# A change to a kernel

A Trainium2 kernel in raw Bass. Each change is traced through the code before it is run; then its result is given, and at the end why.

## The inputs

From the reference program:

~~~python
kernel_name = 'mk_vit_tower_d1_tok_img1024_r4_e47d9e'
~~~

The reference program's inputs, by name, type and shape:

~~~text
x: float32 [64, 3, 96, 96]
L0_tok_cls_token: float32 [1, 1, 256]
L0_tok_cls_pos_embedding: float32 [1, 1, 256]
L0_tok_ln1_g: float32 [768]
L0_tok_ln1_b: float32 [768]
L0_tok_W: float32 [768, 256]
L0_tok_bias: float32 [256]
L0_tok_ln2_g: float32 [256]
L0_tok_ln2_b: float32 [256]
L0_attn_Wqkv: float32 [256, 768]
L0_attn_bqkv: float32 [768]
L0_attn_Wout: float32 [256, 256]
L0_attn_bout: float32 [256]
L0_ffn_W1: float32 [1024, 256]
L0_ffn_b1: float32 [1024]
L0_ffn_W2: float32 [256, 1024]
L0_ffn_b2: float32 [256]
~~~

## The kernel

This version passes the check below. Parts that the changes do not touch are left out, as marked.

~~~python
from contextlib import ExitStack
import numpy as np
import concourse.bass as bass
from concourse import mybir
ALU = mybir.AluOpType
ACT = mybir.ActivationFunctionType
AX = mybir.AxisListType
F32 = mybir.dt.float32
BF16 = mybir.dt.bfloat16
B, CH, IMG, PS = 64, 3, 96, 16
HP = IMG // PS
TOK = HP * HP + 1
D = 256
NH, HD = 16, 16
F = 1024
PD = CH * PS * PS
KP = PD // 128
NT = B * TOK // 128
RL = B * TOK - 128 * NT
COLS = B * TOK
NP = B // 2
PW = 2 * TOK
K3 = 3 * TOK
SPAN = 64 + TOK
V3 = 3 * TOK
VW = HD + 1
HC = NH // 2
VROW = 2 * HC * VW
LAG = 9
HB = LAG - 2
# ... lines 31 to 48 left out
    hot = row[:, None] % TOK == np.arange(TOK)[None, :]
# ... lines 50 to 58 left out
FTAB = 128 + NH + 2 + 2 + 2 + TOK + D
NTAB = FTAB + 2 * (NT + 1) * HD
# ... lines 61 to 70 left out
def vit_block(nc, a, out):
    with ExitStack() as ctx:
# ... lines 73 to 76 left out
        tab = sb("tab", [128, NTAB])
        ident = tab[:, 0:128]
        vmask_o, pmask_o = 128, 128 + NH
        taken_o = pmask_o + 2
        patch_o, cls_o, hot_o, pe_o = taken_o + 2, taken_o + 3, taken_o + 4, taken_o + 4 + TOK
        cos_o, sin_o = FTAB, FTAB + (NT + 1) * HD
        w_in = sb("w_in", [128, KP, D])
        byp = sb("byp", [128, 2 * KP + 2])
        b1n, g1, b_v = byp[:, 0:KP], byp[:, KP:2 * KP], byp[:, 2 * KP:2 * KP + 2]
        wide = sb("wide", [128, 2 * D + F])
        g2, fb1, fb2 = wide[:, 0:D], wide[:, D:D + F], wide[:, D + F:2 * D + F]
        w_qk = sb("w_qk", [128, 2, 2 * D])
        w_v = sb("w_v", [128, 2, D])
        w_o = sb("w_o", [128, 2, D])
        w1t = sb("w1t", [128, 2, F], BF16)
        w2t = sb("w2t", [128, 8, D], BF16)
        pos_rows = sb("pos_rows", [K3, 5 * D], BF16)
        PE_ROWS, C_ROWS, QK_ROWS, O_ROWS = (0, D), (D, 2 * D), (2 * D, 4 * D), (4 * D, 5 * D)
        hot = sb("hot", [K3, COLS], BF16)
        onesf = sb("onesf", [128, 128])
        ones_c = sb("ones_c", [128, 1])
        nhalf = sb("nhalf", [128, 1])
# ... lines 99 to 107 left out
        qkT = sb("qkT", [128, 6, COLS])
        vsc = nc.dram_tensor("vsc", (COLS + 16, VROW), F32, kind="Internal").ap()
        def carve(region, layout):
            at, made = 0, []
# ... lines 112 to 125 left out
        w_raw, offs, brow, bhi, bres, bmid = carve(early, [
            ([KP, D], F32), ([7 * D], F32), ([2 * D], F32), ([5 * D], BF16), ([5 * D], F32), ([5 * D], BF16)])
        cls0, cls1, b2n, bfix, qko = (offs[0:K3, a * D:b * D] for a, b in ((0, 1), (1, 2), (2, 3), (3, 4), (4, 7)))
# ... lines 129 to 133 left out
        later = carve(pix[:, GPX:NT * PD], 2 * [
            ([NH, 64], F32), ([HC, 2, TOK], F32), ([NH], F32), ([NH], F32), ([2, 128], BF16), ([D], F32)]
            + 4 * [([D], F32)] + 4 * [([2, 2, HC * VW], F32)])
        pr, pT, mx, rec, nT, ob = zip(later[:6], later[6:12])
# ... lines 138 to 151 stand in the diff
        ).split()
        S = {n: sem(n) for n in names}
        ld_x = [sem(f"ld_x{t}") for t in range(NT + 1)]
        def cols(canvas, t, n):
            return canvas[:, :, bass.ds(128 * t, n)]
        def spread_row(v, n, parts=128):
            return bass.AP(v.tensor, v.offset, [[0, parts], [1, n]])
# ... lines 159 to 167 left out
        hnT = [sb(f"hnT{u}", [128, 2, 128]) for u in range(HB)]
        vt = two("vt", [128, 2, HC, VW])
# ... lines 170 to 172 left out
        def rows(t):
            return RL if isinstance(t, int) and t == NT else 128
        def war(eng, s, t, behind=2):
            if not isinstance(t, int) or t >= behind:
                eng.wait_ge(S[s], t - behind + 1)
        def apart(eng, s, n):
            eng.wait_ge(s, n)
            eng.sem_inc(S["apart"], 1)
        ps_xT = bass.AP(ps, 0, [[4096, 128], [128, KP], [1, 128]])
        def ps_y(u):
            return ps[:, 2 + u, 0:D]
# ... lines 184 to 198 stand in the diff
            return (PW * p + PW - 1) // 128 + 1
        ps_z = ps[:, 0, 0:D]
        ps_nT = ps[:, 1, 0:D].rearrange("p (k c) -> p k c", k=2)
        ps_f = bass.AP(ps, 1024, [[4096, 128], [1, F]])
# ... lines 203 to 206 left out
        @block.sync
        def _(sp):
            def load_x(t):
                n = rows(t)
# ... lines 211 to 225 stand in the diff
                sp.wait_ge(S["v_evac"], t + 1)
                sp.dma_start(vsc[128 * t:128 * t + n, :], vt[t % 2][0:n, :, :, :].rearrange("p e g c -> p (e g c)")
                             ).then_inc(S[f"v_stored{t % 2}"], 16)
            def load_values(p):
                if p < 4:
                    sp.wait_ge(S["v_zero"], p + 1)
                else:
                    sp.wait_ge(S["o_ready"], p - 3)
                for e in range(2):
# ... lines 235 to 241 stand in the diff
                store_values(t)
            sp.wait_ge(S["v_stored0"], 16 * (NT // 2))
            sp.wait_ge(S["v_stored1"], 16 * (NT // 2))
            for p in range(4):
                load_values(p)
            store_values(NT)
            sp.wait_ge(S["v_stored0"], 16 * (NT // 2 + 1))
# ... lines 249 to 251 left out
            for t in range(NT + 1):
                sp.wait_ge(S["e_out"], t + 1)
                n = rows(t)
                sp.dma_start(flat_out[128 * t:128 * t + n, :], ob[t % 2][0:n, :]).then_inc(S[f"stored{t % 2}"], 16)
            sp.wait_ge(S["stored0"], 16 * (NT // 2 + 1))
# ... lines 257 to 269 stand in the diff
                    mm = pe.matmul(ps[0:K3, 7, 0:D], bass.AP(byp, 2 * KP + k, [[2 * KP + 2, 128], [0, K3]]),
                                   w_o[:, k, :], start=(k == 0), stop=(k == 1))
                mm.then_inc(S["orow"], 1)
            def add_rows(dst, t, which, only=False):
                a0, a1 = which
                return pe.matmul(dst, hot[:, bass.ds(128 * t, rows(t))], pos_rows[:, a0:a1], start=only, stop=True)
            def turn_pixels(t):
                pe.wait_ge(S["x_norm"], t + 1)
                war(pe, "x_evac", t, 1)
                n = rows(t)
                for k in range(KP):
                    mm = pe.transpose(ps_xT[:, k, 0:n], xn[t % 2][0:n, 128 * k:128 * k + 128], ident[0:n, 0:n])
                mm.then_inc(S["x_turned"], 1)
            def patch_product(t):
# ... lines 284 to 297 stand in the diff
            def value_product(t):
                pe.wait_ge(S["h_canvas"], min(t + HB - 1, NT + 1))
                war(pe, "v_evac", t, 1)
                if t == 0:
                    pe.wait_ge(S["ld_v"], 16)
                n = rows(t)
                for k in range(2):
                    mm = pe.matmul(ps_v[0:n, :], hnT[t % HB][:, k, 0:n], w_v[:, k, :], start=(k == 0), stop=(k == 1))
                mm.then_inc(S["v_ready"], 1)
            def turn_h(t):
                pe.wait_ge(S["h_norm"], t + 1)
                war(pe, "h_canvas", t, 1)
                war(pe, "v_evac", t, HB)
                n = rows(t)
                for k in range(2):
                    mm = pe.transpose(ps_hT[:, k, 0:n], hn[t % 2][0:n, 128 * k:128 * k + 128], ident[0:n, 0:n])
# ... lines 314 to 327 stand in the diff
                n = rows(t)
                for k in range(4):
                    mm = pe.transpose(ps_qkT[:, k, 0:n], qa[t % 2][0:n, 128 * k:128 * k + 128], ident[0:n, 0:n])
                mm.then_inc(S["qk_turned"], 1)
            def weight_total():
# ... lines 333 to 338 stand in the diff
                if live(s - LAG - 2, NT + 1):
                    turn_qk(s - LAG - 2)
                if live(s - 1, NT + 1):
                    if s == 15:
                        weight_total()
                    patch_product(s - 1)
                if live(s, NT + 1):
                    turn_pixels(s)
                if live(s - LAG, NT + 1):
                    qk_product(s - LAG)
# ... lines 349 to 357 stand in the diff
                war(pe, "s_sub", p, 1)
                for c in range(2):
                    for r in range(4):
                        for i in range(2):
                            at0 = PW * p + TOK * i
                            rhs = bass.AP(qkT, qkT[32 * r:32 * r + 32, 2 + c, at0:at0 + TOK].offset,
                                          [[6 * COLS, 32], [2 * COLS, 2], [1, TOK]])
                            dst = ps[64 * i:64 * i + TOK, r, 2 * TOK * c:2 * TOK * c + 2 * TOK]
                            mm = pe.matmul(dst.rearrange("p (e t) -> p e t", e=2),
                                           qkT[32 * r:32 * r + 32, c, at0:at0 + TOK], rhs, start=True, stop=True)
                mm.then_inc(S["s_ready"], 1)
            def turn_probs(p, b):
                pe.wait_ge(S["s_exp"], p + 1)
                war(pe, f"p_evac{b}", p, 1)
                for g in range(4):
                    at0 = 2 * 64 * (4 * (b - 4) + g)
                    flat = pr[p % 2][0:SPAN, :, :].rearrange("p h t -> p (h t)")
# ... lines 375 to 421 stand in the diff
            pe.wait_ge(S["w_done"], 2)
            def out_product(t):
                pe.wait_ge(S["o_canvas"], min(NP, (128 * t + 127) // PW + 1))
                war(pe, "r_sum", t, 1)
# ... lines 426 to 428 left out
                add_rows(ps_z[0:n, :], t, O_ROWS).then_inc(S["z_ready"], 1)
            def turn_n(t):
# ... lines 431 to 433 left out
                for k in range(2):
                    mm = pe.transpose(ps_nT[:, k, 0:n], hn[t % 2][0:n, 128 * k:128 * k + 128], ident[0:n, 0:n])
                mm.then_inc(S["n_turned"], 1)
            def up(t):
# ... lines 438 to 440 left out
                for j in range(2):
                    for k in range(2):
                        mm = pe.matmul(ps_f[0:n, 512 * j:512 * j + 512], nT[t % 2][:, k, 0:n],
                                       w1t[:, k, 512 * j:512 * j + 512], start=(k == 0), stop=(k == 1))
                mm.then_inc(S["f_ready"], 1)
            def turn_hidden(t):
# ... lines 447 to 449 left out
                for k in range(8):
                    mm = pe.transpose(ps_n2T[:, k, 0:n], hd[t % 3][0:n, 128 * k:128 * k + 128], ident[0:n, 0:n])
                mm.then_inc(S["f_turned"], 1)
            def down(t):
# ... lines 454 to 456 left out
                for k in range(8):
                    mm = pe.matmul(ps_e(t % 2)[0:n, :], n2T[t % 2][:, k, 0:n], w2t[:, k, :], start=(k == 0),
                                   stop=(k == 7))
                mm.then_inc(S["e_ready"], 1)
# ... lines 461 to 471 left out
            attention_step(NP + 1)
            ffn_step(0)
            attention_step(NP + 2)
            for s in range(1, NT + 8):
# ... lines 476 to 486 stand in the diff
                v.wait_ge(ld_x[t], 16)
                n = rows(t)
                for j in range(2):
                    v.bn_stats(st[t % 2][0:n, j, :], ximg[0:n, t, PD // 2 * j:PD // 2 * (j + 1)]
                               ).then_inc(S["x_stat"], 1)
            def pixel_mean(t):
                v.wait_ge(S["x_stat"], 2 * t + 2)
                war(v, "x_nmr", t)
                n = rows(t)
                v.bn_aggr(mv[t % 2][0:n, 0, :], st[t % 2][0:n, 0:2, :]).then_inc(S["x_aggr"], 1)
            def pixel_var(t):
                v.wait_ge(S["x_aggr"], t + 1)
                war(v, "x_norm", t)
                n = rows(t)
                v.tensor_scalar(rs[t % 2][0:n, 0:1], mv[t % 2][0:n, 0, 1:2], EPS, None, ALU.add
                                ).then_inc(S["x_var"], 1)
            def y_stats(t):
                v.wait_ge(S["y_ready"], t + 1)
                n = rows(t)
                v.bn_stats(st[t % 2][0:n, 2, :], ps_y(t % 2)[0:n, :]).then_inc(S["y_stat"], 1)
# ... lines 507 to 519 left out
            def h_first(t):
# ... lines 521 to 524 left out
                v.scalar_tensor_tensor(out=h[0:n, t, :], in0=ymid[t % 2][0:n, :], scalar=rs[t % 2][0:n, 1:2],
                                       in1=ps_pos[0:n, :], op0=ALU.mult, op1=ALU.add).then_inc(S["h_ready"], 1)
# ... lines 527 to 540 left out
            def tcol(o):
                return tab[0:K3, o:o + 1]
            def leave_out(out, part, less, src):
                return v.scalar_tensor_tensor(out=out, in0=part, scalar=tcol(taken_o + less), in1=src,
                                              op0=ALU.mult, op1=ALU.add)
            qo, py = slice(2 * D, 5 * D), slice(0, 2 * D)
# ... lines 547 to 590 stand in the diff
                v.wait_ge(S["w_sc"], 1)
                v.reciprocal(wrc[:, :], wsc[:, :]).then_inc(S["w_rc"], 1)
            def patch_step(s):
                if live(s - 3, NT + 1):
                    h_mean(s - 3)
                if live(s - LAG - 1, NT + 1):
                    rotate_cos(s - LAG - 1)
                if live(s - 3, NT + 1):
                    h_var(s - 3)
                if live(s - LAG - 1, NT + 1):
                    rotate_sin(s - LAG - 1)
                if live(s - 2, NT + 1):
                    y_stats(s - 2)
                if s == 16:
                    weight_scales()
                if live(s + 1, NT + 1):
                    pixel_stats(s + 1)
                if live(s - 2, NT + 1):
                    y_mean(s - 2)
                if live(s + 1, NT + 1):
                    pixel_mean(s + 1)
                if live(s - 2, NT + 1):
                    y_var(s - 2)
                if live(s + 1, NT + 1):
                    pixel_var(s + 1)
                if live(s - 2, NT + 1):
# ... lines 617 to 627 stand in the diff
                v.tensor_reduce(mx[u][0:SPAN, :].rearrange("p (r h) -> p r h", r=4), ps_s, AX.X, ALU.max
                                ).then_inc(S["s_max"], 1)
                v.wait_ge(S["s_max"], p + 1)
                war(v, "p_turned5", p)
                v.tensor_tensor(pr[u][0:SPAN, :, 0:TOK].rearrange("p (r h) t -> p r h t", r=4), ps_s,
                                mx[u][0:SPAN, :].rearrange("p (r h) -> p r h", r=4).unsqueeze(3)
                                .to_broadcast([SPAN, 4, 4, TOK]), ALU.subtract).then_inc(S["s_sub"], 1)
            def normalise(p):
                u = p % 2
# ... lines 637 to 644 stand in the diff
            def attention_step(s):
                if live(s - 3, NP):
                    normalise(s - 3)
                if live(s, NP):
# ... lines 649 to 652 left out
            v.wait_ge(S["qk_rot"], NT + 1)
            v.memset(ps[:, 6, 0:NH * VW], 1.0).then_inc(S["a_init"], 1)
            attention_step(1)
            v.wait_ge(S["qk_canvas"], NT + 1)
            v.memset(ps[:, 7, 0:NH * VW], 1.0).then_inc(S["a_init"], 1)
            for s in range(2, NP + 3):
                attention_step(s)
            def residual(t):
                v.wait_ge(S["z_ready"], t + 1)
                n = rows(t)
                v.tensor_tensor(h[0:n, t, :], ps_z[0:n, :], h[0:n, t, :], ALU.add).then_inc(S["r_sum"], 1)
# ... lines 664 to 682 left out
            def step_size(x, c, t):
                v.wait_ge(S[f"{x}_amax"], t + 1)
                n = rows(t)
                v.tensor_scalar(sc[t % 8][0:n, c + 1:c + 2], sc[t % 8][0:n, c:c + 1], EPS, 1.0 / QB, ALU.max,
                                ALU.mult).then_inc(S[f"{x}_xs"], 1)
            def steps_per_unit(x, c, t):
                v.wait_ge(S[f"{x}_xs"], t + 1)
# ... lines 690 to 695 stand in the diff
                n = rows(t)
                v.scalar_tensor_tensor(out=hd[t % 3][0:n, :], in0=ps_f[0:n, :], scalar=sc[t % 8][0:n, 3:4],
                                       in1=fb1[0:n, :], op0=ALU.mult, op1=ALU.add).then_inc(S["f_sum"], 1)
            def finish(t):
# ... lines 700 to 706 left out
                v.scalar_tensor_tensor(out=ob[u][0:n, :], in0=ps_e(u)[0:n, :], scalar=sc[t % 8][0:n, 7:8],
                                       in1=h[0:n, t, :], op0=ALU.mult, op1=ALU.add).then_inc(S["e_out"], 1)
# ... lines 709 to 732 left out
                    step_size("r", 0, s - 2)
            for s in range(NT + 10):
                ffn_step(s)
# ... lines 736 to 746 stand in the diff
                act.wait_ge(S["x_nmr"], t + 1)
                war(act, "x_turned", t)
                n = rows(t)
                act.activation(xn[t % 2][0:n, :], ximg[0:n, t, :], ACT.Identity, bias=nmr[t % 2][0:n, 0:1],
                               scale=rs[t % 2][0:n, 0:1]).then_inc(S["x_norm"], 1)
            def pixels_out(t):
                act.wait_ge(S["x_turned"], t + 1)
                war(act, "y_ready", t)
                n = rows(t)
                act.activation(xT[t % 2][:, :, 0:n], ps_xT[:, :, 0:n], ACT.Copy).then_inc(S["x_evac"], 1)
            def h_normal(t):
# ... lines 758 to 760 left out
                act.activation(hn[t % 2][0:n, :], h[0:n, t, :], ACT.Identity, bias=nmr[t % 2][0:n, 1:2],
                               scale=rs[t % 2][0:n, 2:3]).then_inc(S["h_norm"], 1)
            def h_out(t):
# ... lines 764 to 766 left out
                act.activation(hnT[t % HB][:, :, 0:n], ps_hT[:, :, 0:n], ACT.Copy).then_inc(S["h_canvas"], 1)
            def values_out(t):
                act.wait_ge(S["v_ready"], t + 1)
                act.wait_ge(S["h_turned"], min(t + HB, NT + 1))
# ... lines 771 to 778 left out
            def qk_out(t):
                act.wait_ge(S["qk_turned"], t + 1)
                if t == 0:
                    act.wait_ge(S["b_done"], 2)
                n = rows(t)
                at0 = 128 * t
                act.activation(qkT[:, 0:2, at0:at0 + n], ps_qkT[:, 0:2, 0:n], ACT.Copy)
                for e in range(2):
                    ins = act.activation(qkT[:, 2 + 2 * e:4 + 2 * e, at0:at0 + n], ps_qkT[:, 2:4, 0:n], ACT.Copy,
                                         scale=tab[:, pmask_o + e:pmask_o + e + 1])
                ins.then_inc(S["qk_canvas"], 1)
            def patch_step(s):
                if live(s, NT + 1):
                    pixels_normal(s)
                if live(s - 4, NT + 1):
                    h_out(s - 4)
                if live(s - LAG - 1, NT + 1):
                    values_out(s - LAG - 1)
                if live(s - 3, NT + 1):
                    h_normal(s - 3)
                if live(s - LAG - 2, NT + 1):
                    qk_out(s - LAG - 2)
# ... lines 801 to 835 stand in the diff
                g0 = 4 * (b - 4)
                act.activation(pT[p % 2][0:SPAN, g0:g0 + 4, :, :], ps_pT(b), ACT.Copy).then_inc(S[f"p_evac{b}"], 1)
            def exponentials(p):
                act.wait_ge(S["s_sub"], p + 1)
                x = pr[p % 2][0:SPAN, :, 0:TOK]
# ... lines 841 to 848 stand in the diff
                if live(s, NP):
                    exponentials(s)
            attention_step(0)
            patch_step(NT + LAG + 2)
# ... lines 853 to 856 left out
            def tokens_rounded(t):
                act.wait_ge(S["r_rc"], t + 1)
                n = rows(t)
                act.activation(hn[t % 2][0:n, :], hn[t % 2][0:n, :], ACT.Identity, bias=magic[0:n, :],
                               scale=sc[t % 8][0:n, 2:3]).then_inc(S["r_rnd"], 1)
# ... lines 862 to 871 left out
            def hidden_rounded(t):
                act.wait_ge(S["f_rc"], t + 1)
                n = rows(t)
                act.activation(hd[t % 3][0:n, :], hd[t % 3][0:n, :], ACT.Identity, bias=magic[0:n, :],
                               scale=sc[t % 8][0:n, 6:7]).then_inc(S["f_rnd"], 1)
# ... lines 877 to 891 left out
                if live(s - 3, NT + 1):
                    hidden_out(s - 3)
            for s in range(NT + 4):
# ... lines 895 to 901 stand in the diff
                pool.tensor_tensor(rs[u][0:n, i:i + 1], rs[u][0:n, i:i + 1], nhalf[0:n, :], ALU.pow
                                   ).then_inc(S[done], 1)
            def add_rotated(t):
                u = t % 2
                pool.wait_ge(S["qk_rot"], t + 1)
                n = rows(t)
                pool.tensor_tensor(qa[u][0:n, :], qa[u][0:n, :], qb[u][0:n, :], ALU.add).then_inc(S["qk_sum"], 1)
            def shift(i, c, t, ready, done):
                pool.wait_ge(S[ready], t + 1)
                n = rows(t)
                pool.tensor_scalar(nmr[t % 2][0:n, i:i + 1], mv[t % 2][0:n, c, 0:1], rs[t % 2][0:n, c:c + 1], -1.0,
                                   ALU.mult, ALU.mult).then_inc(S[done], 1)
            def patch_step(s):
                if live(s - 3, NT + 1):
                    inverse_root(2, s - 3, (s - 3) % 2, "h_var", "h_rstd")
                    shift(1, 2, s - 3, "h_rstd", "h_nmr")
                if live(s - LAG - 1, NT + 1):
                    add_rotated(s - LAG - 1)
                if live(s - 2, NT + 1):
                    inverse_root(1, s - 2, s % 2, "y_var", "y_rstd")
# ... lines 922 to 944 stand in the diff
            def ternary(i, wf, wt):
                pool.wait_ge(S["w_rc"], 1)
                pool.tensor_scalar(wf[:, :, :], wf[:, :, :], wrc[:, i:i + 1], MAGIC, ALU.mult, ALU.add
                                   ).then_inc(S["w_q"], 1)
                pool.wait_ge(S["w_q"], 2 * i + 1)
                pool.tensor_scalar(wf[:, :, :], wf[:, :, :], -MAGIC, 1.0, ALU.add, ALU.mult).then_inc(S["w_q"], 1)
# ... lines 951 to 954 left out
            pool.wait_ge(S["ld_wide"], 16)
            def add_down_offset(t):
                pool.wait_ge(S["r_norm"], t + 1)
                n = rows(t)
                pool.tensor_tensor(h[0:n, t, :], h[0:n, t, :], fb2[0:n, :], ALU.add).then_inc(S["r_bias"], 1)
            def token_shift(t):
# ... lines 961 to 963 left out
                pool.tensor_scalar(nms[t % 2][0:n, :], mv[t % 2][0:n, 3, 0:1], rs[t % 2][0:n, 3:4], -1.0,
                                   ALU.mult, ALU.mult).then_inc(S["r_nmr"], 1)
# ... lines 966 to 1030 left out
~~~

## The check

Each version is built for the chip and then run in the instruction-level simulator with its race detector on. The run must end, and the outputs must be finite and agree with the reference within bounds. A version can fail by a data race, a semaphore race, a deadlock, NaN or inf, wrong values, a read of memory that it has not written, or a refusal by the build. The simulator fills memory that was never written with NaN and refuses most reads of bytes that still belong to an earlier tile.

## Change 1, to the kernel above

~~~diff
--- before.py
+++ after.py
@@ -138,14 +138,14 @@
         at, vb = later[12:16], later[16:20]
         ps = ctx.enter_context(nc.psum_tensor("ps", [128, 8, 512], F32))
         names = (
-            "apart ld_tab ld_rot ld_w ld_byp ld_offs ld_wide ld_qk ld_v ld_o ld_f1 ld_f2 "
+            "apart ld_tab ld_pe ld_rot ld_w0 ld_w1 ld_byp ld_offs ld_rows ld_g2 ld_wide ld_qk ld_v ld_o ld_f1 ld_f2 "
             "cset crow bmix b_hi b_res b_mid b_done wg_done hot_done "
             "x_stat x_aggr x_var x_rstd x_nmr x_norm x_turned x_evac y_ready pos_ready y_stat y_aggr y_var y_rstd y_mid h_ready "
             "h_stat h_aggr h_var h_rstd h_nmr h_norm h_turned h_canvas qk_ready qk_rot qk_sum qk_turned qk_canvas "
             "w_abs w_tot w_sc w_rc w_q w_done "
             "orow v_ready v_evac v_ones v_stored0 v_stored1 v_zero p_zero vb0 vb1 vb2 vb3 "
             "a_init s_ready s_max s_sub s_exp p_turned4 p_turned5 p_evac4 p_evac5 "
-            "o_ready o_rec o_norm o_turned4 o_turned5 o_canvas4 o_canvas "
+            "o_ready o_rec o_norm o_turned o_canvas "
             "m_set z_ready r_sum r_stat r_aggr r_var r_rstd r_nmr r_norm r_amax r_xs r_rc r_dsc r_rnd r_bias n_turned "
             "n_evac f_ready f_sum f_gelu f_amax f_xs f_rc f_dsc f_rnd f_turned f_evac e_ready e_out "
             "stored0 stored1"
@@ -184,15 +184,18 @@
         ps_pos = ps[:, 4, 0:D]
         ps_hT = ps[:, 5, 0:D].rearrange("p (k c) -> p k c", k=2)
         ps_v = ps[:, 5, D:2 * D]
-        ps_qk = ps[:, 6, :]
+        def qk_bank(t):
+            return 3 if t > NT - LAG + 1 and t % 2 else 6
+        def ps_qk(t):
+            return ps[:, qk_bank(t), :]
         ps_qkT = ps[:, 7, :].rearrange("p (k c) -> p k c", k=4)
         ps_s = bass.AP(ps, 0, [[4096, SPAN], [512, 4], [TOK, 4], [1, TOK]])
         ps_w = ps[:, 2, D:D + 2]
-        O_AT = 4 * SPAN
+        O_AT = NH * VW
         def ps_pT(b):
             return bass.AP(ps, 512 * b, [[4096, SPAN], [SPAN, 4], [64, 2], [1, TOK]])
-        def ps_aT(b):
-            return bass.AP(ps, 512 * b + O_AT, [[4096, 128], [64, 2], [1, TOK]])
+        def ps_aT(u):
+            return bass.AP(ps, 512 * (6 + u) + O_AT, [[4096, 128], [SPAN, 2], [64, 2], [1, TOK]])
         def ps_o(u):
             return ps[0:SPAN, 6 + u, 0:NH * VW].rearrange("p (h c) -> p h c", c=VW)
         def tiles_of(p):
@@ -211,15 +214,28 @@
                 sp.dma_start(ximg[0:n, t, :], a["x"][128 * t:128 * t + n, :]).then_inc(ld_x[t], 16)
             w_rows = a["W"].rearrange("(k p) n -> p k n", p=128)
             load_x(0)
-            sp.dma_start(w_raw[:, 0:3, :], w_rows[:, 0:3, :]).then_inc(S["ld_w"], 16)
-            sp.dma_start(offs[0:48, :], spread_row(a["offsets"], 7 * D, 48)).then_inc(S["ld_offs"], 16)
+            sp.dma_start(w_raw[:, 0:3, :], w_rows[:, 0:3, :]).then_inc(S["ld_w0"], 16)
+            sp.dma_start(w_raw[:, 3:6, :], w_rows[:, 3:6, :]).then_inc(S["ld_w1"], 16)
             load_x(1)
+            load_x(2)
+            sp.wait_ge(S["ld_offs"], 16)
+            load_x(3)
+            sp.dma_start(offs[:, 4 * D:7 * D], spread_row(a["offsets"][4 * D:7 * D], 3 * D, 128)).then_inc(S["ld_rows"], 16)
+            sp.dma_start(w_o[:], a["Wo"].rearrange("(k p) n -> p k n", p=128)).then_inc(S["ld_o"], 16)
+            sp.wait_ge(S["x_norm"], 1)
+            load_x(4)
             sp.dma_start(w_qk[:], a["Wqk"].rearrange("(k p) n -> p k n", p=128)).then_inc(S["ld_qk"], 16)
-            load_x(2)
-            sp.dma_start(w_o[:], a["Wo"].rearrange("(k p) n -> p k n", p=128)).then_inc(S["ld_o"], 16)
-            load_x(3)
+            sp.wait_ge(S["x_norm"], 2)
+            load_x(5)
             sp.dma_start(w_v[:], a["Wv"].rearrange("(k p) n -> p k n", p=128)).then_inc(S["ld_v"], 16)
-            for t in range(4, NT + 1):
+            sp.wait_ge(S["x_norm"], 3)
+            load_x(6)
+            sp.dma_start(tab[:, FTAB:NTAB], a["table"][:, FTAB:NTAB]).then_inc(S["ld_rot"], 16)
+            sp.wait_ge(S["x_norm"], 4)
+            load_x(7)
+            sp.dma_start(wide[:, D:2 * D + F], spread_row(a["rows"][D:2 * D + F], D + F)).then_inc(S["ld_wide"], 16)
+            for t in range(8, NT + 1):
+                sp.wait_ge(S["x_norm"], t - 3)
                 load_x(t)
             def store_values(t):
                 n = 128 if t < NT else RL + 16
@@ -235,7 +251,6 @@
                     src = bass.AP(vsc.tensor, PW * p * VROW + e * HC * VW,
                                   [[VROW, 48], [TOK * VROW, 2], [1, HC * VW]])
                     sp.dma_start(vb[p % 4][64 * e:64 * e + 48, :, e, :], src).then_inc(S[f"vb{p % 4}"], 16)
-            sp.wait_ge(S["x_norm"], 6)
             sp.dma_start(w1[:], a["W1"].rearrange("(k p) n -> p k n", p=128)).then_inc(S["ld_f1"], 16)
             sp.dma_start(w2[:], a["W2"].rearrange("(k p) n -> p k n", p=128)).then_inc(S["ld_f2"], 16)
             for t in range(NT):
@@ -257,13 +272,15 @@
             sp.wait_ge(S["stored1"], 16 * (NT // 2))
         @block.tensor
         def _(pe):
-            pe.wait_ge(S["ld_w"], 32)
-            pe.wait_ge(S["ld_byp"], 16)
-            for k in range(KP):
-                mm = pe.matmul(ps[0:K3, 6, 0:D], bass.AP(byp, k, [[2 * KP + 2, 128], [0, K3]]), w_raw[:, k, :],
-                               start=(k == 0), stop=(k == KP - 1))
-            mm.then_inc(S["crow"], 1)
-            pe.wait_ge(S["ld_tab"], 16)
+            def patch_offset():
+                pe.wait_ge(S["ld_w0"], 16)
+                pe.wait_ge(S["ld_byp"], 16)
+                for k in range(KP):
+                    if k == 3:
+                        pe.wait_ge(S["ld_w1"], 16)
+                    mm = pe.matmul(ps[0:K3, 6, 0:D], bass.AP(byp, k, [[2 * KP + 2, 128], [0, K3]]), w_raw[:, k, :],
+                                   start=(k == 0), stop=(k == KP - 1))
+                mm.then_inc(S["crow"], 1)
             def out_offset():
                 pe.wait_ge(S["ld_o"], 16)
                 for k in range(2):
@@ -284,14 +301,16 @@
                 pe.wait_ge(S["x_evac"], t + 1)
                 war(pe, "y_mid", t)
                 if t == 0:
-                    pe.wait_ge(S["wg_done"], 1)
+                    pe.wait_ge(S["wg_done"], 2)
                 n, dst = rows(t), ps_y(t % 2)
                 for k in range(KP):
                     pe.matmul(dst[0:n, :], xT[t % 2][:, k, 0:n], w_in[:, k, :], start=(k == 0), stop=False)
-                if t == 0:
-                    pe.wait_ge(S["hot_done"], 1)
-                    pe.wait_ge(S["b_done"], 1)
-                add_rows(dst[0:n, :], t, C_ROWS).then_inc(S["y_ready"], 1)
+                if t >= 2:
+                    product_offset(t)
+            def product_offset(t):
+                if t >= 2:
+                    pe.wait_ge(S["hot_done"], min(t, 16))
+                add_rows(ps_y(t % 2)[0:rows(t), :], t, C_ROWS).then_inc(S["y_ready"], 1)
             def position_rows(t):
                 war(pe, "h_ready", t, 1)
                 add_rows(ps_pos[0:rows(t), :], t, PE_ROWS, only=True).then_inc(S["pos_ready"], 1)
@@ -314,14 +333,16 @@
                 mm.then_inc(S["h_turned"], 1)
             def qk_product(t):
                 pe.wait_ge(S["h_canvas"], t + 1)
-                war(pe, "qk_rot", t, 1)
+                war(pe, "qk_rot", t, 2 if t > NT - LAG + 1 else 1)
                 if t == 0:
                     pe.wait_ge(S["ld_qk"], 16)
                     pe.wait_ge(S["b_done"], 2)
-                n = rows(t)
+                if qk_bank(t) == 3:
+                    pe.wait_ge(S["y_mid"], NT)
+                n, dst = rows(t), ps_qk(t)
                 for k in range(2):
-                    pe.matmul(ps_qk[0:n, :], hnT[t % HB][:, k, 0:n], w_qk[:, k, :], start=(k == 0), stop=False)
-                add_rows(ps_qk[0:n, :], t, QK_ROWS).then_inc(S["qk_ready"], 1)
+                    pe.matmul(dst[0:n, :], hnT[t % HB][:, k, 0:n], w_qk[:, k, :], start=(k == 0), stop=False)
+                add_rows(dst[0:n, :], t, QK_ROWS).then_inc(S["qk_ready"], 1)
             def turn_qk(t):
                 pe.wait_ge(S["qk_sum"], t + 1)
                 war(pe, "qk_canvas", t, 1)
@@ -333,6 +354,13 @@
                 pe.wait_ge(S["w_abs"], 2)
                 pe.wait_ge(S["y_mid"], 13)
                 pe.matmul(ps_w, onesf[:, :], wabs[:, :], start=True, stop=True).then_inc(S["w_tot"], 1)
+            def early_step(s):
+                turn_pixels(s)
+                patch_product(s - 1)
+                if s == 5:
+                    out_offset()
+                position_rows(s - 2)
+                turn_h(s - 3)
             def patch_step(s):
                 if live(s - 2, NT + 1):
                     position_rows(s - 2)
@@ -349,9 +377,24 @@
                     value_product(s - LAG)
                 if live(s - 3, NT + 1):
                     turn_h(s - 3)
-                if s == 0:
-                    out_offset()
-            for s in range(NT + LAG + 1):
+            pe.wait_ge(S["cset"], 1)
+            for i in range(13):
+                pe.matmul(ps[:, 7, 0:128], onesf[:, :], onesf[:, :], start=True, stop=True)
+            patch_offset()
+            pe.wait_ge(S["ld_tab"], 16)
+            turn_pixels(0)
+            patch_product(0)
+            turn_pixels(1)
+            patch_product(1)
+            turn_pixels(2)
+            pe.wait_ge(S["hot_done"], 1)
+            pe.wait_ge(S["b_done"], 1)
+            product_offset(0)
+            product_offset(1)
+            position_rows(0)
+            for s in range(3, LAG):
+                early_step(s)
+            for s in range(LAG, NT + LAG + 1):
                 patch_step(s)
             def scores(p):
                 pe.wait_ge(S["qk_canvas"], tiles_of(p))
@@ -375,47 +418,48 @@
                     mm = pe.transpose(ps[0:SPAN, b, SPAN * g:SPAN * g + SPAN], flat[:, at0:at0 + SPAN],
                                       ident[0:SPAN, 0:SPAN])
                 mm.then_inc(S[f"p_turned{b}"], 1)
-            def turn_out(p, b):
+            def turn_out(p):
                 pe.wait_ge(S["o_norm"], p + 1)
-                pe.wait_ge(S[f"p_evac{b}"], min(p + 2, NP))
-                war(pe, "o_canvas4" if b == 4 else "o_canvas", p, 1)
-                m = b - 4
-                pe.transpose(ps[:, b, O_AT:O_AT + SPAN], at[p % 4][0:SPAN, 128 * m:128 * m + 128],
-                             ident[0:SPAN, 0:SPAN]).then_inc(S[f"o_turned{b}"], 1)
+                for m in range(2):
+                    at0 = O_AT + SPAN * m
+                    mm = pe.transpose(ps[:, 6 + p % 2, at0:at0 + SPAN], at[p % 4][0:SPAN, 128 * m:128 * m + 128],
+                                      ident[0:SPAN, 0:SPAN])
+                mm.then_inc(S["o_turned"], 1)
             def keep_warm(p):
-                war(pe, "o_norm", p)
-                pe.matmul(ps[:, 6 + p % 2, NH * VW:512], onesf[:, :], tab[:, 0:512 - NH * VW], start=True, stop=True)
+                pe.matmul(ps[:, 6 + p % 2, O_AT:512], onesf[:, :], tab[:, 0:512 - O_AT], start=True, stop=True)
             def attend(p):
+                war(pe, "o_canvas", p)
+                if p < 2:
+                    pe.wait_ge(S["a_init"], p + 1)
                 keep_warm(p)
                 pe.wait_ge(S["p_evac4"], p + 1)
                 pe.wait_ge(S["p_evac5"], p + 1)
                 pe.wait_ge(S[f"vb{p % 4}"], 32 * (p // 4 + 1))
                 for g in range(HC):
                     for i in range(2):
-                        rhs = vb[p % 4][0:SPAN, i, :, VW * g:VW * g + VW]
+                        rhs = vb[p % 4][:, i, :, VW * g:VW * g + VW]
                         dst = ps[64 * i:64 * i + TOK, 6 + p % 2, 2 * VW * g:2 * VW * g + 2 * VW]
-                        mm = pe.matmul(dst.rearrange("p (e c) -> p e c", e=2), pT[p % 2][0:SPAN, g, i, :], rhs,
+                        mm = pe.matmul(dst.rearrange("p (e c) -> p e c", e=2), pT[p % 2][:, g, i, :], rhs,
                                        start=True, stop=True)
                 mm.then_inc(S["o_ready"], 1)
             def attention_step(s):
                 if live(s, NP):
                     scores(s)
                 if live(s - 3, NP):
-                    turn_out(s - 3, 5)
-                    turn_out(s - 3, 4)
+                    turn_out(s - 3)
                 if live(s - 2, NP):
                     attend(s - 2)
                 if live(s - 1, NP):
                     turn_probs(s - 1, 4)
                     turn_probs(s - 1, 5)
             pe.wait_ge(S["y_mid"], NT + 1)
+            pe.wait_ge(S["qk_rot"], NT)
             attention_step(0)
             patch_step(NT + LAG + 1)
             pe.wait_ge(S["h_ready"], NT + 1)
             pe.wait_ge(S["v_evac"], NT + 1)
             attention_step(1)
             patch_step(NT + LAG + 2)
-            pe.wait_ge(S["a_init"], 2)
             for s in range(2, NP + 1):
                 attention_step(s)
             pe.wait_ge(S["ld_o"], 16)
@@ -476,11 +520,11 @@
                 ffn_step(s)
         @block.vector
         def _(v):
-            v.memset(onesf[:, :], 1.0)
+            v.memset(onesf[:, :], 1.0).then_inc(S["cset"], 1)
+            v.memset(nhalf[:, :], -0.5).then_inc(S["cset"], 1)
             v.memset(ones_c[:, :], 1.0)
             v.memset(less_magic[:, :], -MAGIC)
             v.memset(magic[:, :], MAGIC).then_inc(S["m_set"], 1)
-            v.memset(nhalf[:, :], -0.5).then_inc(S["cset"], 1)
             def htile(t):
                 return h[:, :, :].rearrange("p t d -> p (t d)")[:, bass.ds(D * t, D)]
             def pixel_stats(t):
@@ -547,44 +591,54 @@
             pixel_stats(0)
             pixel_mean(0)
             pixel_var(0)
+            v.wait_ge(S["ld_byp"], 16)
+            for half in range(2):
+                v.wait_ge(S[f"ld_w{half}"], 16)
+                for k in range(3 * half, 3 * half + 3):
+                    ins = v.tensor_scalar(w_in[:, k, :], w_raw[:, k, :], g1[:, k:k + 1], None, ALU.mult)
+                ins.then_inc(S["wg_done"], 1)
+            pixel_stats(1)
+            pixel_mean(1)
+            pixel_var(1)
             v.wait_ge(S["ld_tab"], 16)
-            v.wait_ge(S["ld_offs"], 32)
+            v.wait_ge(S["ld_offs"], 16)
             v.tensor_tensor(cls0, cls0, cls1, ALU.add).then_inc(S["bmix"], 1)
+            v.wait_ge(S["ld_pe"], 16)
             v.scalar_tensor_tensor(out=b2n, in0=b2n, scalar=tcol(patch_o), in1=tab[0:K3, pe_o:pe_o + D],
+                                   op0=ALU.mult, op1=ALU.add).then_inc(S["bmix"], 1)
+            v.wait_ge(S["bmix"], 2)
+            v.scalar_tensor_tensor(out=brow[0:K3, 0:D], in0=cls0, scalar=tcol(cls_o), in1=b2n,
                                    op0=ALU.mult, op1=ALU.add).then_inc(S["bmix"], 1)
             v.wait_ge(S["crow"], 1)
             v.tensor_tensor(bfix, ps[0:K3, 6, 0:D], bfix, ALU.add).then_inc(S["bmix"], 1)
-            v.wait_ge(S["bmix"], 2)
-            v.scalar_tensor_tensor(out=brow[0:K3, 0:D], in0=cls0, scalar=tcol(cls_o), in1=b2n,
-                                   op0=ALU.mult, op1=ALU.add).then_inc(S["bmix"], 1)
-            v.wait_ge(S["bmix"], 3)
+            v.wait_ge(S["bmix"], 4)
             v.tensor_scalar(brow[0:K3, D:2 * D], bfix, tcol(patch_o), None, ALU.mult).then_inc(S["bmix"], 1)
+            pixel_stats(2)
+            pixel_mean(2)
+            pixel_var(2)
             v.wait_ge(S["b_hi"], 1)
             leave_out(bres[0:K3, py], bhi[0:K3, py], 0, brow[0:K3, :]).then_inc(S["b_res"], 1)
             v.wait_ge(S["b_mid"], 1)
             leave_out(pos_rows[:, py], bmid[0:K3, py], 1, bres[0:K3, py]).then_inc(S["b_done"], 1)
-            v.wait_ge(S["orow"], 1)
-            v.tensor_tensor(qko[:, 2 * D:3 * D], ps[0:K3, 7, 0:D], qko[:, 2 * D:3 * D], ALU.add).then_inc(S["bmix"], 1)
-            v.wait_ge(S["b_hi"], 2)
-            leave_out(bres[0:K3, qo], bhi[0:K3, qo], 0, qko).then_inc(S["b_res"], 1)
             nh = 2 * NH
             def rotate_cos(t):
                 u = t % 2
                 v.wait_ge(S["qk_ready"], t + 1)
                 war(v, "qk_turned", t)
                 n = rows(t)
+                if t == 0:
+                    v.wait_ge(S["ld_rot"], 16)
                 cosb = bass.AP(tab, cos_o + HD * t, [[NTAB, n], [0, nh], [1, HD]])
                 v.tensor_tensor(qa[u][0:n, :].rearrange("p (h d) -> p h d", d=HD),
-                                ps_qk[0:n, :].rearrange("p (h d) -> p h d", d=HD), cosb, ALU.mult)
+                                ps_qk(t)[0:n, :].rearrange("p (h d) -> p h d", d=HD), cosb, ALU.mult)
             def rotate_sin(t):
                 u = t % 2
                 n = rows(t)
                 sinb = bass.AP(tab, sin_o + HD * t, [[NTAB, n], [0, nh], [HD // 2, 2], [1, HD // 2]])
-                turned = bass.AP(ps, 6 * 512 + 1, [[4096, n], [HD, nh], [-1, 2], [2, HD // 2]])
+                turned = bass.AP(ps, qk_bank(t) * 512 + 1, [[4096, n], [HD, nh], [-1, 2], [2, HD // 2]])
                 v.tensor_tensor(qb[u][0:n, :].rearrange("p (h a i) -> p h a i", a=2, i=HD // 2), turned, sinb,
                                 ALU.mult).then_inc(S["qk_rot"], 1)
-            v.wait_ge(S["ld_wide"], 16)
-            v.wait_ge(S["ld_rot"], 16)
+            v.wait_ge(S["ld_g2"], 16)
             def weight_scales():
                 v.wait_ge(S["w_tot"], 1)
                 v.tensor_scalar(wsc[:, :], ps_w, 1.0 / NW, EPS, ALU.mult, ALU.max).then_inc(S["w_sc"], 1)
@@ -617,11 +671,18 @@
                     y_centre(s - 2)
                     h_first(s - 2)
                     h_stats(s - 2)
-            patch_step(0)
-            v.wait_ge(S["b_mid"], 2)
-            leave_out(pos_rows[:, qo], bmid[0:K3, qo], 1, bres[0:K3, qo]).then_inc(S["b_done"], 1)
-            for s in range(1, NT + LAG + 1):
+            for s in range(2, NT + LAG + 1):
                 patch_step(s)
+                if s == 5:
+                    v.wait_ge(S["ld_rows"], 16)
+                    v.wait_ge(S["orow"], 1)
+                    v.tensor_tensor(qko[:, 2 * D:3 * D], ps[0:K3, 7, 0:D], qko[:, 2 * D:3 * D], ALU.add).then_inc(S["bmix"], 1)
+                if s == 6:
+                    v.wait_ge(S["b_hi"], 2)
+                    leave_out(bres[0:K3, qo], bhi[0:K3, qo], 0, qko).then_inc(S["b_res"], 1)
+                if s == 8:
+                    v.wait_ge(S["b_mid"], 2)
+                    leave_out(pos_rows[:, qo], bmid[0:K3, qo], 1, bres[0:K3, qo]).then_inc(S["b_done"], 1)
             def soften(p):
                 u = p % 2
                 v.wait_ge(S["s_ready"], p + 1)
@@ -637,8 +698,7 @@
                 v.wait_ge(S["o_ready"], p + 1)
                 v.reciprocal(rec[u][0:SPAN, :].unsqueeze(2), ps_o(u)[:, :, HD:VW]).then_inc(S["o_rec"], 1)
                 v.wait_ge(S["o_rec"], p + 1)
-                war(v, "o_turned4", p, 4)
-                war(v, "o_turned5", p, 4)
+                war(v, "o_turned", p, 4)
                 v.tensor_tensor(at[p % 4][0:SPAN, :].rearrange("p (h c) -> p h c", c=HD), ps_o(u)[:, :, 0:HD],
                                 rec[u][0:SPAN, :].unsqueeze(2).to_broadcast([SPAN, NH, HD]), ALU.mult
                                 ).then_inc(S["o_norm"], 1)
@@ -690,6 +750,8 @@
                 n = rows(t)
                 v.reciprocal(sc[t % 8][0:n, c + 2:c + 3], sc[t % 8][0:n, c + 1:c + 2]).then_inc(S[f"{x}_rc"], 1)
             def hidden_sum(t):
+                if t == 0:
+                    v.wait_ge(S["ld_wide"], 16)
                 v.wait_ge(S["f_ready"], t + 1)
                 v.wait_ge(S["r_dsc"], t + 1)
                 war(v, "f_turned", t, 3)
@@ -736,11 +798,10 @@
         @block.scalar
         def _(act):
             act.dma_start(byp[:], a["by_partition"]).then_inc(S["ld_byp"], 16)
-            act.dma_start(tab[:, 0:FTAB], a["table"][:, 0:FTAB]).then_inc(S["ld_tab"], 16)
-            act.dma_start(w_raw[:, 3:6, :], a["W"].rearrange("(k p) n -> p k n", p=128)[:, 3:6, :]).then_inc(S["ld_w"], 16)
-            act.dma_start(offs[48:112, :], spread_row(a["offsets"], 7 * D, 64)).then_inc(S["ld_offs"], 16)
-            act.dma_start(wide[:, :], spread_row(a["rows"], 2 * D + F)).then_inc(S["ld_wide"], 16)
-            act.dma_start(tab[:, FTAB:NTAB], a["table"][:, FTAB:NTAB]).then_inc(S["ld_rot"], 16)
+            act.dma_start(tab[:, 0:pe_o], a["table"][:, 0:pe_o]).then_inc(S["ld_tab"], 16)
+            act.dma_start(offs[0:K3, 0:4 * D], spread_row(a["offsets"][0:4 * D], 4 * D, K3)).then_inc(S["ld_offs"], 16)
+            act.dma_start(tab[:, pe_o:FTAB], a["table"][:, pe_o:FTAB]).then_inc(S["ld_pe"], 16)
+            act.dma_start(wide[:, 0:D], spread_row(a["rows"][0:D], D)).then_inc(S["ld_g2"], 16)
             act.preload_act_table(ACT.Exp)
             def pixels_normal(t):
                 act.wait_ge(ld_x[t], 16)
@@ -801,35 +862,35 @@
                 if live(s, NT + 1):
                     pixels_out(s)
             pixels_normal(0)
-            act.wait_ge(S["ld_w"], 32)
-            act.wait_ge(S["ld_byp"], 16)
-            for k in range(KP):
-                ins = act.activation(w_in[:, k, :], w_raw[:, k, :], ACT.Copy, scale=g1[:, k:k + 1])
-            ins.then_inc(S["wg_done"], 1)
+            pixels_normal(1)
             pixels_out(0)
             qo, py = slice(2 * D, 5 * D), slice(0, 2 * D)
             act.wait_ge(S["bmix"], 5)
             act.activation(bhi[0:K3, py], brow[0:K3, :], ACT.Copy).then_inc(S["b_hi"], 1)
             act.wait_ge(S["b_res"], 1)
             act.activation(bmid[0:K3, py], bres[0:K3, py], ACT.Copy).then_inc(S["b_mid"], 1)
-            act.wait_ge(S["bmix"], 6)
-            act.activation(bhi[0:K3, qo], qko, ACT.Copy).then_inc(S["b_hi"], 1)
-            act.wait_ge(S["b_res"], 2)
-            act.activation(bmid[0:K3, qo], bres[0:K3, qo], ACT.Copy).then_inc(S["b_mid"], 1)
-            for s in range(1, NT + LAG + 2):
+            pixels_normal(2)
+            pixels_out(1)
+            pixels_out(2)
+            for s in range(3, NT + LAG + 2):
                 patch_step(s)
+                if s == 5:
+                    act.wait_ge(S["bmix"], 6)
+                    act.activation(bhi[0:K3, qo], qko, ACT.Copy).then_inc(S["b_hi"], 1)
+                if s == 7:
+                    act.wait_ge(S["b_res"], 2)
+                    act.activation(bmid[0:K3, qo], bres[0:K3, qo], ACT.Copy).then_inc(S["b_mid"], 1)
                 if s == 10:
                     act.wait_ge(S["ld_f1"], 16)
                     act.activation(w1t[:, :, :], w1[:, :, :], ACT.Abs, accum_out=wabs[:, 0:1]).then_inc(S["w_abs"], 1)
                 if s == 12:
                     act.wait_ge(S["ld_f2"], 16)
                     act.activation(w2t[:, :, :], w2[:, :, :], ACT.Abs, accum_out=wabs[:, 1:2]).then_inc(S["w_abs"], 1)
-            def attended_out(p, b):
-                act.wait_ge(S[f"o_turned{b}"], p + 1)
-                act.wait_ge(S[f"p_turned{b}"], min(p + 3, NP))
+            def attended_out(p):
+                act.wait_ge(S["o_turned"], p + 1)
                 at0 = PW * p
-                act.activation(qkT[:, b - 4, at0:at0 + PW].rearrange("p (i t) -> p i t", i=2), ps_aT(b), ACT.Copy
-                               ).then_inc(S["o_canvas4" if b == 4 else "o_canvas"], 1)
+                act.activation(qkT[:, 0:2, at0:at0 + PW].rearrange("p m (i t) -> p m i t", i=2), ps_aT(p % 2), ACT.Copy
+                               ).then_inc(S["o_canvas"], 1)
             def probs_out(p, b):
                 act.wait_ge(S[f"p_turned{b}"], p + 1)
                 war(act, "o_ready", p)
@@ -841,8 +902,7 @@
                 act.activation(x, x, ACT.Exp, scale=HD ** -0.5).then_inc(S["s_exp"], 1)
             def attention_step(s):
                 if live(s - 3, NP):
-                    attended_out(s - 3, 4)
-                    attended_out(s - 3, 5)
+                    attended_out(s - 3)
                 if live(s - 1, NP):
                     probs_out(s - 1, 4)
                     probs_out(s - 1, 5)
@@ -895,7 +955,7 @@
                 ffn_step(s)
         @block.gpsimd
         def _(pool):
-            pool.wait_ge(S["cset"], 1)
+            pool.wait_ge(S["cset"], 2)
             def inverse_root(i, t, u, ready, done):
                 pool.wait_ge(S[ready], t + 1)
                 n = rows(t)
@@ -922,23 +982,32 @@
                 if live(s + 1, NT + 1):
                     inverse_root(0, s + 1, (s + 1) % 2, "x_var", "x_rstd")
                     shift(0, 0, s + 1, "x_rstd", "x_nmr")
-            inverse_root(0, 0, 0, "x_var", "x_rstd")
-            shift(0, 0, 0, "x_rstd", "x_nmr")
+            def hot_columns(b0, b1):
+                pool.tensor_scalar(hot[:, TOK * b0:TOK * b1].rearrange("p (b t) -> p b t", t=TOK),
+                                   bass.AP(tab, hot_o, [[NTAB, K3], [0, b1 - b0], [1, TOK]]), 1.0, None, ALU.mult
+                                   ).then_inc(S["hot_done"], 1)
+            for t in range(2):
+                inverse_root(0, t, t, "x_var", "x_rstd")
+                shift(0, 0, t, "x_rstd", "x_nmr")
             pool.wait_ge(S["ld_tab"], 16)
-            pool.tensor_scalar(hot[:, :].rearrange("p (b t) -> p b t", t=TOK),
-                               bass.AP(tab, hot_o, [[NTAB, K3], [0, B], [1, TOK]]), 1.0, None, ALU.mult
-                               ).then_inc(S["hot_done"], 1)
-            for u in range(2):
-                ins = pool.memset(vt[u][:, :, :, :], 1.0)
-            ins.then_inc(S["v_ones"], 1)
-            for s in range(NT + 3):
+            hot_columns(0, 7)
+            inverse_root(0, 2, 0, "x_var", "x_rstd")
+            shift(0, 0, 2, "x_rstd", "x_nmr")
+            for s in range(2, NT + 3):
+                if s <= 16:
+                    hot_columns(4 * s - 1, min(B, 4 * s + 3))
+                if s == 6:
+                    for u in range(2):
+                        ins = pool.memset(vt[u][:, :, :, :], 1.0)
+                    ins.then_inc(S["v_ones"], 1)
                 patch_step(s)
             pool.wait_ge(S["x_norm"], NT)
             for u in range(4):
                 pool.memset(vb[u][:, :, :, :], 0.0).then_inc(S["v_zero"], 1)
                 patch_step(NT + 3 + u)
             for u in range(2):
-                ins = pool.memset(pr[u][:, :, TOK:64], 0.0)
+                pool.memset(pr[u][:, :, TOK:64], 0.0)
+                ins = pool.memset(pT[u][96:128, :, :, :], 0.0)
             ins.then_inc(S["p_zero"], 1)
             for s in range(NT + 7, NT + LAG + 2):
                 patch_step(s)
~~~

### Trace

1. Hunks in order.
   - Names: `ld_w` splits in two; `ld_pe ld_rows ld_g2` are new; `o_turned4/5` and `o_canvas4` merge.
   - PSUM: `qk_bank` uses bank 3 or 6; `O_AT` = 272; `ps_aT` moves to banks 6/7.
   - sync: loads reordered and paced by `x_norm`.
   - tensor: warm-up in bank 7, prologue, `early_step`, `product_offset`, `turn_out`, `keep_warm`, `attend` over 128 rows.
   - vector: `cset` twice, `w_in` scaling, the `bmix` chain, q/k/o rows at s = 5, 6, 8.
   - scalar: split loads, `b_hi`/`b_mid` moved, one `attended_out`.
   - gpsimd: `hot_columns` in pieces, `v_ones` at s = 6, zeros in `pT[96:128]`.
   Constants: NT = 18, RL = 64, COLS = 2368, NP = 32, SPAN = 101, K3 = 111.

2. Split loads. `pe_o` = 187, so `ld_tab` brings ident, masks and hot, `ld_pe` brings 187..443, `ld_rot` the rest. Vector waits `ld_pe` before `tab[0:K3, pe_o:...]`, and `rotate_cos(0)` waits `ld_rot`. `keep_warm` reads `tab[:, 0:240]` with no wait of its own; `ld_pe` reaches PE through vector's later `b_done`. `offs[0:K3, 0:4D]` covers cls0..bfix and `offs[:, 4D:7D]` covers qko, guarded by `ld_rows` at s = 5. `wide`: 0:D by `ld_g2`, D:2D+F by `ld_wide`, awaited in `hidden_sum(0)` and on gpsimd.

3. Does the loading hang? `load_x(t)` waits `x_norm >= t-3`, tile t-4 normalised. Vector takes tile t at its step t-1, while ACT normalises tile t-4 at step t-4, so no cycle. Removing `wait_ge(S["x_norm"], 6)` before w1/w2 is covered: the loop ends having waited for 15.

4. `cset`. onesf increments to 1, nhalf to 2. PE's warm-up waits 1 and reads only onesf; gpsimd waits 2 and reads nhalf. Both come from one in-order engine.

5. `bmix` by count: cls0 = 1, b2n = 2, brow = 3, bfix = 4, second brow half = 5, qko = 6. Waits of 2, 4, 5 and 6 sit before the matching reads. Bank 6 holds `crow`; PE next writes it in `qk_product(0)`, behind `b_done` 2. `orow` in bank 7 is next overwritten by `turn_qk(0)`, which needs `b_done` 2 transitively.

6. Prologue deadlock? PE: turn 0, product 0 (`wg_done` 2, `x_evac` 1), turn 1, product 1 (`x_evac` 2), turn 2, then `hot_done` 1 and `b_done` 1. ACT: normal 0, 1, out 0, `bmix` 5, bhi, `b_res` 1, bmid, normal 2, out 1, out 2. Product 1 needs out 1, which needs `bmix` 5, which needs `crow`, already issued. Out 2 needs `y_ready >= 1`, from `product_offset(0)`. That needs `b_done` 1, which needs `b_mid` 1, before out 2 in ACT's order. No cycle. Groups 0 and 1 stay open together but in banks 2 and 3; a start clears only its own 2 KiB bank, as the Trainium skill's PSUM page states.

7. Steps 3..8: s = 3 does turn 3, product 2, position 1, turn_h 0; s = 8 ends with turn 8, product 7; `patch_step(9)` resumes with product 8 and turn 9. Nothing skipped or doubled. Vector starts at 2 and so handles tile 3; gpsimd also starts at 2; tiles 0..2 are explicit on both.

8. `hot` coverage. After count k, images below 4k+3 exist. k = 1: 259 columns against 256 for tiles 0 and 1. k = 2: 407 against 384. Generally 148t+111 >= 128t+128 for t >= 1. s = 16 writes image 63, total 16 increments, matching `min(t, 16)`. `position_rows(t)` comes after `product_offset(t)` on PE. Pool's waits never precede the piece needed: tile 2's piece is written at s = 2, its `y_var` is awaited at s = 4.

9. Delayed q/k/o rows. ACT after step 5 waits `bmix` 6, from vector after step 5. Vector's step 5 needs `pos_ready` 4, issued by PE at its step 5, after `out_offset`. Vector s = 6 waits `b_hi` 2; ACT s = 7 waits `b_res` 2; vector s = 8 waits `b_mid` 2; PE's step 9 waits `b_done` 2. The chain only moves forward. Might the longer life of bres/bmid collide with another tenant of `early`? The region's definition is left out; `qk_out(0)` waits `b_done` 2 before writing `qkT`, which guards the likely tenant.

10. Bank 3 for qk. `t > 10 and odd` gives 11, 13, 15, 17. t = 11 waits `y_mid` 18: every read of the last bank-3 y tile (17) is done, and vector reaches it at step 19, needing only PE steps <= 19, while `qk_product(11)` is at step 20. t = 12 waits `qk_rot >= 11`, so rotate 10 has freed bank 6; t = 13 waits 12, freeing bank 3. t = 18 waits 17, freeing bank 6 from tile 16. `scores(0)` writes banks 0..3 behind `qk_rot` 18, which covers tile 17. `turned` follows `qk_bank(t)` too.

11. Banks 6/7 in attention. Two transposes take columns 272..373 and 373..474, within 512. `turn_out(p)` waits `o_norm` p+1, so vector has left the bank. ACT reads after `o_turned` p+1. The next PE write there is `keep_warm(p+2)`, behind `o_canvas >= p+1`; its vector reader is done because `turn_out(p)` preceded it. `attend(p+1)` and `normalise(p+1)` use the other bank. Bank 6's memset follows rotate 18, bank 7's follows `qk_canvas` 19; `attend(0)`/`attend(1)` wait `a_init` 1/2. Rows 37..63 keep 1.0 below column 272, since `keep_warm` starts at 272.

12. Deadlock there? `attend(s-2)` at PE step s needs `attended_out(s-4)`, in ACT step s-1, which needs PE step s-1 at most. Banks 4/5 now hold only probabilities, and `p_evac{b}` guards their reuse.

13. `attend` over 128 rows: who writes rows 101..127? `vb` is zeroed whole before its DMAs; `pT[u][96:128]` is zeroed by gpsimd, 32 rows from 96. Rows 96..100 are then overwritten by `probs_out`. Is that ordered? The wait on `p_zero` is in left-out lines, but it must precede PE's read of the zeroed `pr[:, :, TOK:64]` in `turn_probs(0)`, and `probs_out(0)` follows `p_turned`. The increment rides the last memset, and the earlier ones precede it on each core. The `x_norm` NT wait frees the pixels beneath. Rows of `vb` holding a neighbour image meet zeros in `pT`.

14. `qkT[:, 0:2, at0:at0+74]` is overwritten after pair p's scores; `scores` of other pairs reads other columns. Input and output shapes are both 128×2×2×37.

15. `w_in` on vector: `ld_byp`, `ld_w0` and `ld_w1` precede it, and `wg_done` reaches 2. Legal SBUF operands with a [128,1] scalar.

16. Weighing: no printed line leaves an access unordered or a wait unsatisfiable. The riskiest new access is the 128-row read of `pT`, closed by `pool.memset(pT[u][96:128, :, :, :], 0.0)` under `p_zero`; next is bank 3 reuse, closed by `y_mid` NT and `qk_rot` NT. What remains is left-out lines (uses of old names, the region behind `early`). The forecast is a pass.

Verdict before the run: it passes the check (chance of passing: 87 in 100).

### Result

The version deadlocked.

~~~text
DeadlockException: Deadlock detected!
simulate(): machine quiescent with 19 timeline(s) still parked — deadlock:
  core 0 I-3785: parked on SemWait { wait: SyncWait { sync_type: semaphore, id: 149, ant_name: Some("qk_ready"), wait_mode: sem_ge_imm, wait_value: Some(3), wait_reg: None }, receive_overhead_ns: 11 }
  core 0 I-5087: parked on SemWait { wait: SyncWait { sync_type: semaphore, id: 114, ant_name: Some("ld_f1"), wait_mode: sem_ge_imm, wait_value: Some(16), wait_reg: None }, receive_overhead_ns: 8 }
  core 0 I-575: parked on SemWait { wait: SyncWait { sync_type: semaphore, id: 130, ant_name: Some("x_norm"), wait_mode: sem_ge_imm, wait_value: Some(12), wait_reg: None }, receive_overhead_ns: 12 }
  core 0 I-6037: parked on SemWait { wait: SyncWait { sync_type: semaphore, id: 143, ant_name: Some("h_var"), wait_mode: sem_ge_imm, wait_value: Some(10), wait_reg: None }, receive_overhead_ns: 35 }
[cut]
~~~

## Trying a fix

The scalar queue waits for `ld_f1` 16 after its `patch_step(10)`. By then it has normalised tiles 0 to 10, so `x_norm` is 11. The sync queue waits for `x_norm` 12, which is `t - 3` at t = 15, and issues the W1 load only after that loop. Neither can move; vector's wait for `qk_ready` 3 is a consequence. Step 3 looked only at tile loads and took the final wait of 15 as cover for the weights. The same pacing also delays `store_values(0)` until `x_norm` 15, while scalar step 12, which evacuates values tile 2 into the two-slot `vt`, likely waits for that store with only 13 counted. Ending the pacing by 11 frees both. Moving only the weight loads would leave the second wait.

~~~diff
--- before.py
+++ after.py
@@ -236,5 +236,5 @@
             sp.dma_start(wide[:, D:2 * D + F], spread_row(a["rows"][D:2 * D + F], D + F)).then_inc(S["ld_wide"], 16)
             for t in range(8, NT + 1):
-                sp.wait_ge(S["x_norm"], t - 3)
+                sp.wait_ge(S["x_norm"], min(t - 3, 11))
                 load_x(t)
             def store_values(t):
~~~

Count 11 comes from tile 10, before the scalar wait for `ld_f1`, so the remaining tile loads, both weight loads and then the stores can be issued. Each tile has its own `ximg` slot, and the original issued these loads unpaced. The weight loads still follow more than the original six normalised tiles. The patch adds no storage. Later bank 3 reuse, attention and left-out lines remain untested by this run, so a hidden fault is possible. Chance of passing: 82 in 100.

The patched version failed with a data race.

~~~text
RaceCondition: Serialization hazard (Pool instruction with Q7 core 6 writing SBUF partitions 96-111 then Pool instruction with Q7 core 0 writing SBUF partitions 96-111): the earlier instruction is Pool instruction #138 and engine Pool is only synchronized with Pool instructions through #133 when the current instruction issues; two Q7 cores both reading, or both writing, the same 16 SBUF partitions at the same time can corrupt data and hang the Pool engine (seen on trn2 hardware). Make the Pool engine wait for the earlier instruction's completion before it issues the current one.
Earlier instruction:
I-6153 :  PL Memset out=[dt.float32@ximg_set+4645:[[14592, 128], [64, 16], [1, 27]]] mode=Const constant=0 
Current instruction:
I-6154 :  PL Memset out=[dt.float32@ximg_set+1406464:[[14592, 32], [1, 592]]] mode=Const constant=0 
~~~

### A second try, on top of the first

The run ends in a race, not the deadlock, so the pacing fault is gone and a second fault that it hid now shows. I-6153 clears the pad of `pr[0]` on 128 partitions, where core 6 serves 96-111. I-6154 is change 1's `pool.memset(pT[u][96:128, :, :, :], 0.0)`: it starts at partition 96, so core 0 serves 96-111. Pool is synchronised only through #133, while the earlier write is #138. The second pass of the loop and the full-height `add_rotated` of the following `patch_step` meet the same swap in reverse. A repair can supply completion waits or explicit drains at each swap, or keep one core per partition. Clearing all 128 rows of `pT` does the latter at every place without a new semaphore. Its first 101 rows are overwritten by `probs_out`.

~~~diff
--- before.py
+++ after.py
@@ -1008,5 +1008,5 @@
             for u in range(2):
                 pool.memset(pr[u][:, :, TOK:64], 0.0)
-                ins = pool.memset(pT[u][96:128, :, :, :], 0.0)
+                ins = pool.memset(pT[u][:, :, :, :], 0.0)
             ins.then_inc(S["p_zero"], 1)
             for s in range(NT + 7, NT + LAG + 2):
~~~

All four memsets now start at partition 0, so each core writes its own 16 partitions in order and the last increment still covers them. The wider write uses the same columns, freed by `x_norm` NT. Rows 0 to 95 need the ordering before `probs_out` that rows 96 to 100 already needed; it likely rests on a left-out `p_zero` wait. Storage and counts stay unchanged. The remaining risk is a later fault in attention that neither run reached. Chance of passing: 84 in 100.

The patched version passed the check.

The pass bears out both patches together. The run with the first patch alone had already passed the point of the deadlock, and no run tested the memset patch alone. The patched version was not run on a chip. Both patches cure their faults. The first gives up separate pacing for tiles 15 to 18, and the second writes 96 more rows of each `pT`. The first try's second wait, on the `vt` store, and the second try's order through `p_zero` are guesses at left-out lines, marked likely.

## Why change 1 failed

Two in-order queues must not each hold the signal that the other awaits; the rule comes from the code. A chip would hang too, since the Trainium skill's hang page names unsatisfiable semaphore waits as a cause (not run). Unpaced tile loads and a single wait for 6 protected the weight loads before.

Its GPSIMD page gives the base of the second rule: consecutive Pool instructions are no barrier between Q7 cores. The race message adds that two cores both writing the same 16 partitions at once can corrupt data and hang the Pool engine. Before, the printed pad and `vb` memsets kept one start partition.

The trace in hindsight. Step 3 went wrong. It says "so no cycle" after comparing `load_x(t)` only with the normalising steps, then calls the removed wait "covered: the loop ends having waited for 15". It asked only whether 15 is at least 6, a question of ordering. It did not ask who consumes `ld_f1`, although the diff prints that wait as context.

Step 13 missed the second fault. It notes "32 rows from 96", then says of the memsets that "the earlier ones precede it on each core". That order per core does not order rows 96 to 127, because their core changes with the start partition.

Step 16's claims that no printed line leaves an access unordered or a wait unsatisfiable are therefore both false. Steps 8 and 11 hold on recount, including the `hot` columns and the bank columns 272, 373 and 474.

To carry over. When waits are added or strengthened ahead of a DMA on an in-order queue, find every consumer of that DMA's semaphore and compute how far the awaited counter can rise before the consumer blocks. A larger wait value may keep the order and still close a cycle. When a Pool instruction starts at another partition than an earlier Pool instruction whose completion Pool has not awaited, check which core serves each partition in both.
